# A change to a kernel

A Trainium2 kernel in Tile for eight cores. Each change is traced through the code before it is run; then its result is given, and at the end why.

## The inputs

From the reference program:

~~~python
kernel_name = 'mk_adaln_d1_jaxref_r8_930825'
~~~

The reference program's inputs, by name, type and shape, before any split over the cores:

~~~text
L0_attn_hidden_states: bfloat16 [1, 1024, 512]
L0_attn_wq: bfloat16 [512, 512]
L0_attn_bq: bfloat16 [512]
L0_attn_wk: bfloat16 [512, 512]
L0_attn_bk: bfloat16 [512]
L0_attn_wv: bfloat16 [512, 512]
L0_attn_bv: bfloat16 [512]
L0_attn_wl: bfloat16 [512, 512]
L0_attn_bl: bfloat16 [512]
L0_ffn_gate: bfloat16 [8, 16]
L0_ffn_kernel: bfloat16 [512, 512]
L0_ffn_bias: bfloat16 [512]
L0_ffn_lora_A: bfloat16 [16, 32, 512]
L0_ffn_lora_B: bfloat16 [16, 512, 32]
L0_ffn_lora_A_shared: bfloat16 [32, 512]
L0_ffn_lora_B_shared: bfloat16 [512, 32]
L0_c: bfloat16 [1, 512]
L0_wmod: bfloat16 [512, 3072]
~~~

## The kernel

This version passes the check below.

~~~python
from contextlib import ExitStack
from concourse import bass, mybir, libnrt
from concourse.libnrt import CoreAddress, get_dma_mask_from_physical, logical_to_physical_core_id
BF = mybir.dt.bfloat16
F32 = mybir.dt.float32
ALU = mybir.AluOpType
ACTF = mybir.ActivationFunctionType
AX = mybir.AxisListType
GROUPS = [list(range(8))]
MESH = ("core_a", "core_b", "hbm")
def input_shard_spec():
    return {
        "L0_attn_hidden_states": (None, MESH, None),
        "L0_ffn_gate": (MESH, None),
        "L0_wmod": (None, MESH),
    }
def kernel(tc, ins, outs):
    ins = {k: v[tuple(slice(None) for _ in v.shape)] for k, v in ins.items()}
    with ExitStack() as stack:
        sb = stack.enter_context(tc.sbuf_pool(name="sb", bufs=1))
        banks = {b: stack.enter_context(tc.psum_pool(name="bank" + b, bufs=1)) for b in "ABCDEFGH"}
        stack.enter_context(tc.manual_schedule())
        body(tc, ins, outs[0], sb, banks)
def body(tc, ins, out, sb, banks):
    nc = tc.nc
    V, S, G, PE, SP = nc.vector, nc.scalar, nc.gpsimd, nc.tensor, nc.sync
    qd = [slice(r * 32, (r + 1) * 32) for r in range(4)]
    def t(shape, dt, name):
        return sb.tile(shape, dt, name=name)
    def psum(bank, shape, dt, name):
        return banks[bank].tile(shape, dt, name=name, tag=bank)
    one = nc.const_aps.tensor(1.0, [128, 512], BF)
    S.preload_act_table_set("natural_log_exp_and_others")
    x = t([128, 512], BF, "x")
    c4 = t([128, 4], BF, "c4")
    wm = t([128, 4, 384], BF, "wm")
    w = {n: [t([128, 2, 512], BF, f"w{n}{h}") for h in range(2)] for n in "kqv"}
    kern = t([128, 4, 512], BF, "kern")
    la = t([128, 4, 512], BF, "la")
    lb = t([128, 64, 32], BF, "lb")
    lbs = t([128, 4, 32], BF, "lbs")
    gbc = t([128, 16], BF, "gbc")
    acat = t([128, 512], BF, "acat")
    bcat = t([128, 512], BF, "bcat")
    brow = t([128, 512], BF, "brow")
    def load_w(n, h):
        src = ins["L0_attn_w" + n].rearrange("(c p) i -> p c i", p=128)
        return SP.dma_start(out=w[n][h][:], in_=src[:, 2 * h:2 * h + 2])
    SP.dma_start(out=c4[:], in_=ins["L0_c"][0].rearrange("(p k) -> p k", p=128))
    SP.dma_start(out=wm[:], in_=ins["L0_wmod"].rearrange("(p k) c -> p k c", p=128))
    SP.dma_start(out=gbc[:], in_=ins["L0_ffn_gate"].to_broadcast([128, 16]))
    SP.dma_start(out=x[:], in_=ins["L0_attn_hidden_states"][0])
    load_w("k", 0)
    load_w("k", 1)
    load_w("q", 0)
    V.memset(brow[:], 0.0)
    for i, n in enumerate("kqv"):
        SP.dma_start(out=brow[i:i + 1, :], in_=ins["L0_attn_b" + n][None, :])
    wps = psum("F", [128, 256], F32, "wps")
    def fill(n):
        for _ in range(n):
            PE.matmul(wps[:], one[:, 0:128], one[:, 0:256], start=True, stop=True)
    fill(15)
    ident = t([128, 128], BF, "ident")
    G.memset(ident[:], 0.0)
    G.affine_select(out=ident[:], in_=ident[:], compare_op=ALU.not_equal, fill=1.0, base=0,
                    pattern=[[-1, 128]], channel_multiplier=1)
    qp = t([128, 32, 32], BF, "qp")
    kp = t([128, 32, 32], BF, "kp")
    eps = t([128, 1], F32, "eps")
    nmean = t([128, 128], BF, "nmean")
    s4 = t([128, 4, 32], BF, "s4")
    i32 = t([128, 32], F32, "i32")
    i8 = t([128, 8], F32, "i8")
    m4 = t([128, 4], F32, "m4")
    m16 = t([128, 16], F32, "m16")
    vbd0 = t([128, 2304], BF, "vbd")
    vbd = vbd0[:].rearrange("p (s r t) -> p s r t", s=32, r=4)
    kbd0 = t([128, 4096], BF, "kbd")
    kbd = kbd0[:].rearrange("p (s r t) -> p s r t", s=32, r=4)
    V.memset(eps[:], 1e-5)
    V.memset(s4[:], 0.0)
    V.memset(kp[:, :, 16:32], 0.0)
    V.tensor_reduce(i32[:], ident[:].rearrange("p (r q) -> p q r", q=32), AX.X, ALU.add)
    V.tensor_reduce(m4[:], ident[:].rearrange("p (r q) -> p r q", q=32), AX.X, ALU.add)
    V.tensor_reduce(m16[:], ident[:].rearrange("p (n g) -> p n g", g=8), AX.X, ALU.add)
    V.tensor_reduce(i8[:], ident[:].rearrange("p (n g) -> p g n", g=8), AX.X, ALU.add)
    V.memset(bcat[64:128], 0.0)
    V.memset(acat[64:128], 0.0)
    e4 = t([128, 4], F32, "e4")
    S.activation(e4[:], c4[:], ACTF.Exp, scale=-1.0)
    V.tensor_scalar(e4[:], e4[:], 1.0, None, ALU.add)
    V.reciprocal(e4[:], e4[:])
    V.tensor_tensor(e4[:], e4[:], c4[:], ALU.mult)
    V.tensor_copy(s4[:, :, 0], e4[:])
    V.tensor_tensor(s4[:, :, 1], e4[:], s4[:, :, 0], ALU.subtract)
    S.activation(vbd0[:, 0:2048].rearrange("p (a b) -> p a b", b=512), one.unsqueeze(1).to_broadcast([128, 4, 512]), ACTF.Copy, scale=0.0)
    S.activation(vbd0[:, 2048:2304], one[:, 0:256], ACTF.Copy, scale=0.0)
    V.memset(qp[:, :, 16:32], 0.0)
    pn = t([128, 4], F32, "pn")
    pg = t([128, 1], F32, "pg")
    tmp = t([128, 4, 4], F32, "tmp")
    tmp2 = t([128, 16], F32, "tmp2")
    V.tensor_tensor(tmp[:], gbc[:].rearrange("p (k n) -> p k n", n=4), m4[:].unsqueeze(1).to_broadcast([128, 4, 4]), ALU.mult)
    V.tensor_tensor(tmp2[:], gbc[:], m16[:], ALU.mult)
    V.tensor_reduce(pn[:], tmp[:], AX.X, ALU.add)
    V.tensor_reduce(pg[:], tmp2[:], AX.X, ALU.add)
    mrow_p = psum("A", [96, 128], F32, "mrow_p")
    for k in range(4):
        for c in range(3):
            PE.matmul(mrow_p[c * 32:(c + 1) * 32], s4[:, k], wm[:, k, c * 128:(c + 1) * 128], start=k == 0, stop=k == 3,
                      skip_group_check=True)
    mrow = t([96, 128], BF, "mrow")
    mrow_i = S.activation(mrow[:], mrow_p[:], ACTF.Identity, bias=i32[0:96, 2:3])
    fill(3)
    mall = t([96, 8, 128], BF, "mall")
    def stats(src, name, mid=None):
        st = t([128, 6], F32, "st" + name)
        mv = t([128, 2], F32, "mv" + name)
        rstd = t([128, 1], F32, "rstd" + name)
        V.bn_stats(st[:], src)
        V.bn_aggr(mv[:], st[:])
        S.activation(rstd[:], mv[:, 1:2], ACTF.Ln, bias=eps[:])
        S.activation(rstd[:], rstd[:], ACTF.Exp, scale=-0.5)
        return mv, rstd
    with tc.collective(replica_groups=GROUPS, shared_outs=[mall[:]], sems=1) as cc:
        (rs,) = cc.sems
        inc = cc.remote_dma_broadcast_einops(mall[:], mrow[:], remote_sem=rs, repeat="R p c -> S p R c")
        mv1, rstd1 = stats(x[:], "1")
        cc.wait_inc(rs, inc, acquire=[mall[:]])
    G.memset(kbd0[:].bitcast(F32), 0.0)
    for r in range(4):
        G.memset(vbd[qd[r], :, r, 16], 1.0)
    sync = mybir.DependencyInfo(mybir.DependencyClass.Sync, mybir.DependencyReason.DATA)
    dma = load_w("q", 1)
    tc.add_manual_dep(dma.ins, mrow_i.ins.name, sync, reason="let the exchange go first")
    load_w("v", 0)
    load_w("v", 1)
    SP.dma_start(out=la[:], in_=ins["L0_ffn_lora_A"].rearrange("n r i -> (n r) i").rearrange("(k p) i -> p k i", p=128))
    SP.dma_start(out=acat[32:64, :], in_=ins["L0_ffn_lora_A_shared"])
    SP.dma_start(out=kern[:], in_=ins["L0_ffn_kernel"].rearrange("(k p) o -> p k o", p=128))
    SP.dma_start(out=lbs[:], in_=ins["L0_ffn_lora_B_shared"].rearrange("(p j) r -> p j r", j=4))
    SP.dma_start(out=bcat[64:65, :], in_=ins["L0_ffn_bias"][None, :])
    SP.dma_start(out=lb[:], in_=ins["L0_ffn_lora_B"].rearrange("n (g o) r -> (n g) o r", g=8))
    gsel = t([128, 4, 32], BF, "gsel")
    gsel2 = t([128, 8], BF, "gsel2")
    xh = t([128, 512], BF, "xh")
    sel = t([96, 3, 3], BF, "sel")
    d32 = ident[0:96, 0:96].rearrange("p (c q) -> p c q", q=32)
    V.tensor_tensor(sel[:, 2], d32[:, :, 0], d32[:, :, 1], ALU.add)
    for i in range(2):
        V.tensor_tensor(sel[:, i], sel[:, 2], d32[:, :, 2], ALU.add)
    V.tensor_copy(sel[:, 0, 0:1], sel[:, 2, 0:1])
    V.tensor_copy(sel[:, 1, 2:3], sel[:, 2, 2:3])
    gcol = t([128, 128], BF, "gcol")
    V.memset(gcol[:], 0.0)
    V.tensor_scalar(xh[:], x[:], mv1[:, 0:1], rstd1[:], ALU.subtract, ALU.mult)
    wT = {n: t([128, 4, 512], BF, "wT" + n) for n in "kqv"}
    def transpose_w(n, half, bank, kcs=(0, 1, 2, 3)):
        tp = psum(bank, [128, len(kcs), 2, 128], BF, "tp")
        for i, kc in enumerate(kcs):
            for o in range(2):
                PE.transpose(tp[:, i, o], w[n][half][:, o, kc * 128:(kc + 1) * 128], ident[:])
        dst = wT[n][:].rearrange("p k (h f) -> p k h f", h=2)[:, kcs[0]:kcs[-1] + 1, half]
        return lambda copy: copy(dst, tp[:].rearrange("p k o f -> p k (o f)"))
    transpose_w("k", 0, "B")(S.copy)
    fill(2)
    transpose_w("k", 1, "C", (0, 1))(V.tensor_copy)
    transpose_w("k", 1, "D", (2, 3))(S.copy)
    xt_p = [psum("E", [128, 3, 128], BF, "xt_p"), psum("G", [128, 1, 128], BF, "xt_p")]
    for k in range(4):
        PE.transpose(xt_p[k // 3][:, k % 3], xh[:, k * 128:(k + 1) * 128], ident[:])
    cols_p = psum("A", [128, 24], F32, "cols_p")
    cols = t([128, 24], F32, "cols")
    def columns(rs):
        for r in rs:
            PE.matmul(cols_p[:, 3 * r:3 * r + 3], mall[:, r], sel[:, {1: 0, 2: 1}.get(r % 4, 2)], start=True, stop=True)
    columns((0, 1, 2))
    V.tensor_copy(cols[:, 0:9], cols_p[:, 0:9])
    class Half:
        def __init__(self, n, h, bank):
            self.n, self.cs = n, slice(h * 256, (h + 1) * 256)
            self.p = psum(bank, [128, 256], F32, f"p{n}{h}")
            PE.matmul(self.p[:], ident[:, "kqv".index(n):"kqv".index(n) + 1].to_broadcast([128, 128]), brow[:, self.cs],
                      start=True, stop=False)
        def run(self, lhs, kcs=(0, 1, 3, 2)):
            for kc in kcs:
                PE.matmul(self.p[:], lhs[:, kc], wT[self.n][:, kc, self.cs], start=False, stop=kc == kcs[-1])
    hT = t([128, 4, 128], BF, "hT")
    hTp = t([128, 4, 128], BF, "hTp")
    for k in (0, 1, 2):
        V.tensor_scalar(hT[:, k], xt_p[0][:, k], cols[:, 4 + k:5 + k], cols[:, k:k + 1], ALU.mult, ALU.add)
    for k in (3,):
        S.activation(hT[:, k], xt_p[1][:, 0], ACTF.Identity, scale=cols[:, 4 + k:5 + k], bias=cols[:, k:k + 1])
    for k in range(3):
        G.tensor_scalar(gsel[:, k], i32[:], pn[:, k:k + 1], None, ALU.mult)
    for k in (0, 1, 2, 3):
        G.tensor_copy(hTp[:, k].rearrange("p (c a r) -> p c a r", c=4, a=8),
                      hT[:, k].rearrange("p (r a c) -> p c a r", r=4, a=8))
    evq0 = transpose_w("q", 0, "B")
    kh = [Half("k", 0, "C"), Half("k", 1, "D")]
    columns((3, 4, 5, 6, 7))
    evq0(S.copy)
    sg = t([128, 2, 4], F32, "sg")
    ag = t([128, 2, 4], F32, "ag")
    colb = t([128, 4, 2], BF, "colb")
    graw = cols[:].rearrange("p (j k) -> p j k", k=4)[:, 2:6:3]
    V.tensor_copy(cols[:, 9:24], cols_p[:, 9:24])
    V.tensor_scalar(sg[:], graw, 0.0, 0.5, ALU.is_ge, ALU.subtract)
    V.scalar_tensor_tensor(ag[:], graw, -1.0, graw, ALU.mult, ALU.max)
    V.tensor_copy(colb[:].rearrange("p k j -> p j k"), cols[:, 12:20].rearrange("p (j k) -> p j k", k=4))
    V.scalar_tensor_tensor(gcol[:, 0:8].rearrange("p (j k) -> p j k", k=4), ag[:], 0.25, sg[:], ALU.max, ALU.mult)
    def heads(tile, h):
        return tile[:, h * 16:(h + 1) * 16, 0:16]
    def evac_heads(dst, half, h):
        S.copy(heads(dst, h), half.p[:].rearrange("p (h d) -> p h d", d=16))
    def block_transpose(dst, src, h):
        V.transpose(dst[:, :, h * 16:(h + 1) * 16].rearrange("p s h -> p h s"), src[:, h * 16:(h + 1) * 16])
    kT = t([128, 32, 32], BF, "kT")
    qT = t([128, 32, 32], BF, "qT")
    grow = t([128, 128], BF, "grow")
    def block_diagonal(eng, r, ts=slice(0, 32)):
        eng.tensor_copy(kbd[qd[r], :, r, ts], kT[qd[r], :, ts])
    qh = [Half("q", 0, "H"), None]
    kh[0].run(hT)
    evac_heads(kp, kh[0], 0)
    evq1a = transpose_w("q", 1, "E", (0, 1))
    evq1b = transpose_w("q", 1, "G", (2, 3))
    pv = t([128, 2], BF, "pv")
    evq1a(V.tensor_copy)
    evq1b(S.copy)
    block_transpose(kT, kp, 0)
    block_diagonal(V, 0, slice(0, 16))
    kh[1].run(hT)
    evac_heads(kp, kh[1], 1)
    block_transpose(kT, kp, 1)
    block_diagonal(V, 0, slice(16, 32))
    qh[1] = Half("q", 1, "B")
    qh[0].run(hT)
    evac_heads(qp, qh[0], 0)
    block_transpose(qT, qp, 0)
    G.tensor_scalar(gsel[:, 3], i32[:], pn[:, 3:4], None, ALU.mult)
    for h in range(2):
        for r in (2, 3):
            block_diagonal(G, r, slice(h * 16, (h + 1) * 16))
    G.tensor_scalar(gsel2[:], i8[:], pg[:], None, ALU.mult)
    grow_p = psum("A", [128, 128], BF, "grow_p")
    PE.transpose(grow_p[:], gcol[:], ident[:])
    qh[1].run(hT)
    S.activation(grow[:], grow_p[:], ACTF.Copy, scale=2.0)
    evac_heads(qp, qh[1], 1)
    block_diagonal(V, 1)
    block_transpose(qT, qp, 1)
    V.memset(pv[64:128], 0.0)
    V.memset(pv[64:65, 0:1], 1.0)
    V.memset(nmean[:], -1.0 / (512 * 128))
    evv0 = transpose_w("v", 0, "C")
    def gate_rows(j, bank):
        gp = psum(bank, [128, 512], F32, "gp")
        for k in range(4):
            jk = j * 4 + k
            PE.matmul(gp[:, k * 128:(k + 1) * 128], ident[:, jk:jk + 1].to_broadcast([128, 128]), grow[:], start=True, stop=True)
        gt = t([128, 512], BF, f"gate{j}")
        return gt, lambda: S.copy(gt[:], gp[:])
    gb, evgb = gate_rows(1, "A")
    evv1 = transpose_w("v", 1, "D")
    evv0(S.copy)
    evgb()
    evv1(S.copy)
    kg = t([128, 4, 512], BF, "kg")
    for k in range(4):
        G.tensor_tensor(kg[:, k], kern[:, k], gb[:], ALU.mult)
    vs = t([128, 16, 32], BF, "vs")
    vh = [Half("v", 0, "G"), Half("v", 1, "C")]
    vh[0].run(hTp)
    S.copy(vs[:, :, 0:16], vh[0].p[:].rearrange("p (t d) -> p d t", d=16))
    scs = []
    for b in range(2):
        sc = psum("HB"[b], [128, 4, 4, 32], F32, "sc")
        for a in range(4):
            for c in range(4):
                s32 = (b * 4 + a) * 4 + c
                PE.matmul(sc[c * 32:(c + 1) * 32, a], qT[:, s32], kbd[:, s32], start=a == 0, stop=False,
                          skip_group_check=True)
        scs.append(sc)
    nms = []
    for b in range(2):
        nm = t([128, 16], BF, f"nm{b}")
        V.tensor_reduce(nm[:], scs[b][:].rearrange("p a r t -> p (a r) t"), AX.X, ALU.max, negate=True)
        nms.append(nm)
    Ps = []
    def softmax_exp(b):
        PE.matmul(scs[b][:].rearrange("p a r t -> p (a r) t"), ident[:], nms[b][:].unsqueeze(2).to_broadcast([128, 16, 32]),
                  start=False, stop=True, skip_group_check=True)
        P = t([128, 16, 32], BF, f"P{b}")
        S.activation(P[:], scs[b][:].rearrange("p a r t -> p (a r) t"), ACTF.Exp, scale=0.25)
        Ps.append(P)
    vh[1].run(hTp)
    softmax_exp(0)
    V.tensor_copy(vs[:, :, 16:32], vh[1].p[:].rearrange("p (t d) -> p d t", d=16))
    ga, evga = gate_rows(0, "A")
    softmax_exp(1)
    evga()
    vT = t([128, 32, 16], BF, "vT")
    PT = t([128, 32, 32], BF, "PT")
    V.transpose(vT[:].rearrange("p s d -> p d s"), vs[:])
    V.transpose(PT[:, 0:16], Ps[0][:])
    for r in (3, 2):
        S.copy(vbd[qd[r], :, r, 0:16], vT[qd[r]])
    for r in (0, 1):
        V.tensor_copy(vbd[qd[r], :, r, 0:16], vT[qd[r]])
    V.transpose(PT[:, 16:32], Ps[1][:])
    a_p = psum("E", [32, 512], F32, "a_p")
    for k in range(4):
        PE.matmul(a_p[:], gsel[:, k], la[:, k], start=k == 0, stop=k == 3)
    bs_p = psum("D", [32, 4, 128], BF, "bs_p")
    for j in range(4):
        PE.transpose(bs_p[:, j], lbs[:, j], ident[:])
    S.copy(acat[0:32, :], a_p[:])
    S.copy(bcat[32:64, :].rearrange("r (p j) -> r j p", j=4), bs_p[:])
    bT_p = psum("A", [128, 16, 8], F32, "bT_p")
    for g in range(16):
        PE.matmul(bT_p[:, g], lb[:, 4 * g:4 * g + 4], gsel2[:], start=True, stop=True)
    bv = bcat[0:32, :].rearrange("r (og g c) -> r c g og", og=8, c=4)
    for c in range(4):
        S.copy(bv[:, c], bT_p[qd[c]])
    V.tensor_tensor(bcat[:], bcat[:], gb[:], ALU.mult)
    aT_p = psum("E", [128, 4, 128], BF, "aT_p")
    for k in range(4):
        PE.transpose(aT_p[:, k], acat[:, k * 128:(k + 1) * 128], ident[:])
    aT = t([128, 4, 128], BF, "aT")
    S.copy(aT[:], aT_p[:])
    z_p = psum("G", [128, 512], F32, "z_p")
    u_p = psum("C", [128, 512], F32, "u_p")
    def zu(k):
        PE.matmul(z_p[:], colb[:, k, 0:1].to_broadcast([128, 128]), kg[:, k], start=k == 0, stop=False)
        PE.matmul(u_p[:], colb[:, k, 1:2].to_broadcast([128, 128]), kg[:, k], start=k == 0, stop=False)
    zu(0)
    zu(1)
    p_p = psum("A", [128, 2], F32, "p_p")
    cps = []
    for b in range(2):
        cp = psum("HB"[b], [128, 16, 17], F32, "cp")
        for a in range(4):
            for r in range(4):
                i = (b * 4 + a) * 4 + r
                PE.matmul(cp[r * 32:(r + 1) * 32, a * 4:(a + 1) * 4], PT[:, i], vbd[:, i, :, 0:17], start=True, stop=True,
                          skip_group_check=True)
        cps.append(cp)
    for k in range(4):
        PE.matmul(p_p[:], aT[:, k], colb[:, k], start=k == 0, stop=k == 3)
    S.copy(pv[0:64], p_p[0:64])
    zu(2)
    zu(3)
    cx = t([128, 16, 32], BF, "cx")
    for b in range(2):
        ri = t([128, 16], F32, f"ri{b}")
        V.reciprocal(ri[:], cps[b][:, :, 16])
        V.tensor_tensor(cx[:, :, b * 16:(b + 1) * 16].rearrange("p d s -> p s d"), cps[b][:, :, 0:16],
                        ri[:].unsqueeze(2).to_broadcast([128, 16, 16]), ALU.mult)
    cT = t([128, 32, 16], BF, "cT")
    V.transpose(cT[:].rearrange("p h d -> p d h"), cx[:])
    w2s = t([128, 4, 512], BF, "w2s")
    PE.matmul(z_p[:], pv[:, 0:1].to_broadcast([128, 128]), bcat[:], start=False, stop=True)
    PE.matmul(u_p[:], pv[:, 1:2].to_broadcast([128, 128]), bcat[:], start=False, stop=True)
    z = t([128, 512], F32, "z")
    S.copy(z[:], z_p[:])
    for k in range(4):
        w2p = psum("DAED"[k], [128, 512], F32, "w2p")
        PE.matmul(w2p[:], ident[:], kg[:, k], start=True, stop=False)
        PE.matmul(w2p[:], acat[:, k * 128:(k + 1) * 128], bcat[:], start=False, stop=True)
        S.activation(w2s[:, k], w2p[:], ACTF.Copy, scale=cols[:, 16 + k:17 + k])
    u = t([128, 512], BF, "u")
    S.copy(u[:], u_p[:])
    xz = t([128, 512], F32, "xz")
    G.tensor_tensor(xz[:], z[:], x[:], ALU.add)
    cg = t([128, 512], BF, "cg")
    x2 = t([128, 512], BF, "x2")
    V.tensor_tensor(cg[:], cT[:].rearrange("p h d -> p (h d)"), ga[:], ALU.mult)
    V.tensor_tensor(x2[:], cg[:], x[:], ALU.add)
    xt2 = psum("H", [128, 4, 128], BF, "xt2")
    for k in range(4):
        PE.transpose(xt2[:, k], x2[:, k * 128:(k + 1) * 128], ident[:])
    x2T = t([128, 4, 128], BF, "x2T")
    S.copy(x2T[:], xt2[:])
    mean_p = psum("B", [128, 128], F32, "mean_p")
    for k in range(4):
        PE.matmul(mean_p[:], nmean[:], x2T[:, k], start=k == 0, stop=k == 3)
    mrow2 = t([128, 128], BF, "mrow2")
    mv2, rstd2 = stats(x2[:], "2")
    S.copy(mrow2[:], mean_p[:])
    x2z = t([128, 512], F32, "x2z")
    V.tensor_tensor(x2z[:], cg[:], xz[:], ALU.add)
    mine = [t([128, 256], BF, f"mine{h}") for h in range(2)]
    for h in range(2):
        cs = slice(h * 256, (h + 1) * 256)
        f_p = psum("EG"[h], [128, 256], F32, "f_p")
        for kc in range(4):
            PE.matmul(f_p[:], x2T[:, kc], w2s[:, kc, cs], start=kc == 0, stop=False)
        PE.matmul(f_p[:], mrow2[:], u[:, cs], start=False, stop=True)
        V.scalar_tensor_tensor(mine[h][:], f_p[:], rstd2[:], x2z[:, cs], ALU.mult, ALU.add)
    gather = [kbd0[:, h * 2048:h * 2048 + 1792].rearrange("p (r f) -> p r f", r=7) for h in range(2)]
    pieces = [(0, slice(0, 32)), (0, slice(32, 64)), (0, slice(64, 128)), (1, slice(0, 64)), (1, slice(64, 128))]
    with tc.collective(replica_groups=GROUPS, shared_outs=gather, sems=len(pieces)) as cc:
        for arm in tc.SwitchCoreId(engines=[mybir.EngineType.Pool], n=128):
            rank = arm.logical % 8
            phys = [logical_to_physical_core_id(arm.logical - rank + r, 0) for r in range(8)]
            masks = [0] + [get_dma_mask_from_physical(phys[r], phys[0]) for r in range(1, 8)]
            if rank == 0:
                cc.wait_entry_barrier(synchronizes=gather)
                for (h, q), sem in zip(pieces, cc.sems):
                    cc.wait_inc(sem, sum(m.bit_count() for m in masks), acquire=[gather[h][q]])
            else:
                peer = CoreAddress.from_physical(phys[0])
                for (h, q), sem in zip(pieces, cc.sems):
                    cc.remote_dma(gather[h][q, rank - 1], mine[h][q], remote_sem=sem, pid=peer.pnc,
                                  routing_id=peer.rid, dma_engine_mask=masks[rank])
    dst = out[0, 128:, :].rearrange("(r p) f -> p r f", p=128)
    for h in range(2):
        S.dma_start(out=out[0, 0:128, h * 256:(h + 1) * 256], in_=mine[h][:])
    for h, q in pieces:
        SP.dma_start(out=dst[q, :, h * 256:(h + 1) * 256], in_=gather[h][q])
~~~

## The check

Each version is built for the chip and then run in the instruction-level simulator with its race detector on. The run must end, and the outputs must be finite and agree with the reference within bounds. A version can fail by a data race, a semaphore race, a deadlock, NaN or inf, wrong values, a read of memory that it has not written, or a refusal by the build. The simulator fills memory that was never written with NaN and refuses most reads of bytes that still belong to an earlier tile. Tile gives a tile its slot at its first write; tiles of one tag take their slots in the order in which the code first writes them, while other ready work may be reordered; a deadlock over slots is found when the kernel is built. The race detector takes semaphore waits and drains, with what follows from them, as order. Queue order serves between TensorE's matmuls and transposes, except in the row-tile case below; on another engine it does not order a compute instruction's write after an earlier compute instruction's read, whatever the distance. It also counts as data races, when nothing orders them, two engines on one PSUM bank and 32-partition quadrant, reads included; two matmuls from different row tiles of one tiling mode into one bank and quadrant; and two Pool instructions in which different Q7 cores both read or both write the same 16 partitions, the cores being counted from each operand's start partition. A wait on an engine's compute instruction covers its earlier compute instructions. Most reads of SBUF or PSUM bytes last written under another tensor's name are refused, padding included.

## Change 1, to the kernel above

~~~diff
--- before.py
+++ after.py
@@ -38,7 +38,7 @@
     kern = t([128, 4, 512], BF, "kern")
     la = t([128, 4, 512], BF, "la")
     lb = t([128, 64, 32], BF, "lb")
-    lbs = t([128, 4, 32], BF, "lbs")
+    lbs = t([64, 16, 32], BF, "lbs")
     gbc = t([128, 16], BF, "gbc")
     acat = t([128, 512], BF, "acat")
     bcat = t([128, 512], BF, "bcat")
@@ -97,6 +97,9 @@
     S.activation(vbd0[:, 0:2048].rearrange("p (a b) -> p a b", b=512), one.unsqueeze(1).to_broadcast([128, 4, 512]), ACTF.Copy, scale=0.0)
     S.activation(vbd0[:, 2048:2304], one[:, 0:256], ACTF.Copy, scale=0.0)
     V.memset(qp[:, :, 16:32], 0.0)
+    pv = t([128, 2], BF, "pv")
+    V.memset(pv[64:128], 0.0)
+    V.memset(pv[64:65, 0:1], 1.0)
     pn = t([128, 4], F32, "pn")
     pg = t([128, 1], F32, "pg")
     tmp = t([128, 4, 4], F32, "tmp")
@@ -139,7 +142,7 @@
     SP.dma_start(out=la[:], in_=ins["L0_ffn_lora_A"].rearrange("n r i -> (n r) i").rearrange("(k p) i -> p k i", p=128))
     SP.dma_start(out=acat[32:64, :], in_=ins["L0_ffn_lora_A_shared"])
     SP.dma_start(out=kern[:], in_=ins["L0_ffn_kernel"].rearrange("(k p) o -> p k o", p=128))
-    SP.dma_start(out=lbs[:], in_=ins["L0_ffn_lora_B_shared"].rearrange("(p j) r -> p j r", j=4))
+    SP.dma_start(out=lbs[32:64], in_=ins["L0_ffn_lora_B_shared"].rearrange("(p j) r -> p j r", j=16))
     SP.dma_start(out=bcat[64:65, :], in_=ins["L0_ffn_bias"][None, :])
     SP.dma_start(out=lb[:], in_=ins["L0_ffn_lora_B"].rearrange("n (g o) r -> (n g) o r", g=8))
     gsel = t([128, 4, 32], BF, "gsel")
@@ -227,6 +230,9 @@
     evq1a = transpose_w("q", 1, "E", (0, 1))
     evq1b = transpose_w("q", 1, "G", (2, 3))
     pv = t([128, 2], BF, "pv")
+    aT = t([128, 4, 128], BF, "aT")
+    zu = t([128, 512], BF, "zu")
+    V.memset(aT[:, :, 64:128], 0.0)
     evq1a(V.tensor_copy)
     evq1b(S.copy)
     block_transpose(kT, kp, 0)
@@ -251,9 +257,10 @@
     evac_heads(qp, qh[1], 1)
     block_diagonal(V, 1)
     block_transpose(qT, qp, 1)
-    V.memset(pv[64:128], 0.0)
-    V.memset(pv[64:65, 0:1], 1.0)
-    V.memset(nmean[:], -1.0 / (512 * 128))
+    V.memset(zu[:], 0.0)
+    V.memset(nmean[:], 0.0)
+    V.memset(nmean[:, 1:2], -1.0 / 512)
+    V.transpose(bcat[32:64, :].rearrange("r (p j) -> r j p", j=16), lbs[32:64])
     evv0 = transpose_w("v", 0, "C")
     def gate_rows(j, bank):
         gp = psum(bank, [128, 512], F32, "gp")
@@ -270,10 +277,17 @@
     kg = t([128, 4, 512], BF, "kg")
     for k in range(4):
         G.tensor_tensor(kg[:, k], kern[:, k], gb[:], ALU.mult)
+    ga, evga = gate_rows(0, "E")
+    a_p = psum("A", [32, 512], F32, "a_p")
+    def lora_a(ks):
+        for k in ks:
+            PE.matmul(a_p[:], gsel[:, k], la[:, k], start=k == 0, stop=k == 3)
+    lora_a((0,))
     vs = t([128, 16, 32], BF, "vs")
     vh = [Half("v", 0, "G"), Half("v", 1, "C")]
     vh[0].run(hTp)
     S.copy(vs[:, :, 0:16], vh[0].p[:].rearrange("p (t d) -> p d t", d=16))
+    evga()
     scs = []
     for b in range(2):
         sc = psum("HB"[b], [128, 4, 4, 32], F32, "sc")
@@ -298,46 +312,34 @@
     vh[1].run(hTp)
     softmax_exp(0)
     V.tensor_copy(vs[:, :, 16:32], vh[1].p[:].rearrange("p (t d) -> p d t", d=16))
-    ga, evga = gate_rows(0, "A")
     softmax_exp(1)
-    evga()
     vT = t([128, 32, 16], BF, "vT")
     PT = t([128, 32, 32], BF, "PT")
     V.transpose(vT[:].rearrange("p s d -> p d s"), vs[:])
     V.transpose(PT[:, 0:16], Ps[0][:])
-    for r in (3, 2):
-        S.copy(vbd[qd[r], :, r, 0:16], vT[qd[r]])
-    for r in (0, 1):
+    S.copy(vbd[qd[3], :, 3, 0:16], vT[qd[3]])
+    for r in (0, 1, 2):
         V.tensor_copy(vbd[qd[r], :, r, 0:16], vT[qd[r]])
     V.transpose(PT[:, 16:32], Ps[1][:])
-    a_p = psum("E", [32, 512], F32, "a_p")
-    for k in range(4):
-        PE.matmul(a_p[:], gsel[:, k], la[:, k], start=k == 0, stop=k == 3)
-    bs_p = psum("D", [32, 4, 128], BF, "bs_p")
-    for j in range(4):
-        PE.transpose(bs_p[:, j], lbs[:, j], ident[:])
+    lora_a((1, 2, 3))
     S.copy(acat[0:32, :], a_p[:])
-    S.copy(bcat[32:64, :].rearrange("r (p j) -> r j p", j=4), bs_p[:])
-    bT_p = psum("A", [128, 16, 8], F32, "bT_p")
+    bT_p = psum("D", [128, 16, 8], F32, "bT_p")
     for g in range(16):
         PE.matmul(bT_p[:, g], lb[:, 4 * g:4 * g + 4], gsel2[:], start=True, stop=True)
     bv = bcat[0:32, :].rearrange("r (og g c) -> r c g og", og=8, c=4)
     for c in range(4):
         S.copy(bv[:, c], bT_p[qd[c]])
     V.tensor_tensor(bcat[:], bcat[:], gb[:], ALU.mult)
+    zu_p = psum("G", [2, 512], F32, "zu_p")
+    def zu_part(ks):
+        for k in ks:
+            PE.matmul(zu_p[:], colb[:, k], kg[:, k], start=k == 0, stop=False)
+    zu_part((0, 1, 2))
     aT_p = psum("E", [128, 4, 128], BF, "aT_p")
     for k in range(4):
         PE.transpose(aT_p[:, k], acat[:, k * 128:(k + 1) * 128], ident[:])
-    aT = t([128, 4, 128], BF, "aT")
-    S.copy(aT[:], aT_p[:])
-    z_p = psum("G", [128, 512], F32, "z_p")
-    u_p = psum("C", [128, 512], F32, "u_p")
-    def zu(k):
-        PE.matmul(z_p[:], colb[:, k, 0:1].to_broadcast([128, 128]), kg[:, k], start=k == 0, stop=False)
-        PE.matmul(u_p[:], colb[:, k, 1:2].to_broadcast([128, 128]), kg[:, k], start=k == 0, stop=False)
-    zu(0)
-    zu(1)
-    p_p = psum("A", [128, 2], F32, "p_p")
+    S.copy(aT[:, :, 0:64], aT_p[:, :, 0:64])
+    p_p = psum("C", [128, 2], F32, "p_p")
     cps = []
     for b in range(2):
         cp = psum("HB"[b], [128, 16, 17], F32, "cp")
@@ -347,11 +349,25 @@
                 PE.matmul(cp[r * 32:(r + 1) * 32, a * 4:(a + 1) * 4], PT[:, i], vbd[:, i, :, 0:17], start=True, stop=True,
                           skip_group_check=True)
         cps.append(cp)
+    w2s = t([128, 4, 512], BF, "w2s")
+    def merge(k, bank):
+        w2p = psum(bank, [128, 512], F32, "w2p")
+        PE.matmul(w2p[:], ident[:], kg[:, k], start=True, stop=False)
+        PE.matmul(w2p[:], acat[:, k * 128:(k + 1) * 128], bcat[:], start=False, stop=True)
+        S.activation(w2s[:, k], w2p[:], ACTF.Copy, scale=cols[:, 16 + k:17 + k])
     for k in range(4):
         PE.matmul(p_p[:], aT[:, k], colb[:, k], start=k == 0, stop=k == 3)
     S.copy(pv[0:64], p_p[0:64])
-    zu(2)
-    zu(3)
+    merge(0, "D")
+    zu_part((3,))
+    PE.matmul(zu_p[:], pv[:], bcat[:], start=False, stop=True)
+    merge(1, "E")
+    S.copy(zu[0:2], zu_p[:])
+    merge(2, "A")
+    merge(3, "D")
+    xz_p = psum("C", [128, 512], F32, "xz_p")
+    PE.matmul(xz_p[:], ident[:], x[:], start=True, stop=False)
+    PE.matmul(xz_p[:], ident[:, 0:1].to_broadcast([128, 128]), zu[:], start=False, stop=True)
     cx = t([128, 16, 32], BF, "cx")
     for b in range(2):
         ri = t([128, 16], F32, f"ri{b}")
@@ -360,20 +376,6 @@
                         ri[:].unsqueeze(2).to_broadcast([128, 16, 16]), ALU.mult)
     cT = t([128, 32, 16], BF, "cT")
     V.transpose(cT[:].rearrange("p h d -> p d h"), cx[:])
-    w2s = t([128, 4, 512], BF, "w2s")
-    PE.matmul(z_p[:], pv[:, 0:1].to_broadcast([128, 128]), bcat[:], start=False, stop=True)
-    PE.matmul(u_p[:], pv[:, 1:2].to_broadcast([128, 128]), bcat[:], start=False, stop=True)
-    z = t([128, 512], F32, "z")
-    S.copy(z[:], z_p[:])
-    for k in range(4):
-        w2p = psum("DAED"[k], [128, 512], F32, "w2p")
-        PE.matmul(w2p[:], ident[:], kg[:, k], start=True, stop=False)
-        PE.matmul(w2p[:], acat[:, k * 128:(k + 1) * 128], bcat[:], start=False, stop=True)
-        S.activation(w2s[:, k], w2p[:], ACTF.Copy, scale=cols[:, 16 + k:17 + k])
-    u = t([128, 512], BF, "u")
-    S.copy(u[:], u_p[:])
-    xz = t([128, 512], F32, "xz")
-    G.tensor_tensor(xz[:], z[:], x[:], ALU.add)
     cg = t([128, 512], BF, "cg")
     x2 = t([128, 512], BF, "x2")
     V.tensor_tensor(cg[:], cT[:].rearrange("p h d -> p (h d)"), ga[:], ALU.mult)
@@ -390,14 +392,14 @@
     mv2, rstd2 = stats(x2[:], "2")
     S.copy(mrow2[:], mean_p[:])
     x2z = t([128, 512], F32, "x2z")
-    V.tensor_tensor(x2z[:], cg[:], xz[:], ALU.add)
+    V.tensor_tensor(x2z[:], cg[:], xz_p[:], ALU.add)
     mine = [t([128, 256], BF, f"mine{h}") for h in range(2)]
     for h in range(2):
         cs = slice(h * 256, (h + 1) * 256)
         f_p = psum("EG"[h], [128, 256], F32, "f_p")
         for kc in range(4):
             PE.matmul(f_p[:], x2T[:, kc], w2s[:, kc, cs], start=kc == 0, stop=False)
-        PE.matmul(f_p[:], mrow2[:], u[:, cs], start=False, stop=True)
+        PE.matmul(f_p[:], mrow2[:], zu[:, cs], start=False, stop=True)
         V.scalar_tensor_tensor(mine[h][:], f_p[:], rstd2[:], x2z[:, cs], ALU.mult, ALU.add)
     gather = [kbd0[:, h * 2048:h * 2048 + 1792].rearrange("p (r f) -> p r f", r=7) for h in range(2)]
     pieces = [(0, slice(0, 32)), (0, slice(32, 64)), (0, slice(64, 128)), (1, slice(0, 64)), (1, slice(64, 128))]
~~~

### Trace

1. The diff, hunk by hunk.
 - `lbs` becomes `[64, 16, 32]`, a 1024-byte row.
 - An early `pv = t([128, 2], BF, "pv")` is added with memsets of `pv[64:128]` and `pv[64:65, 0:1]`.
 - The `lbs` load goes to `lbs[32:64]` with `j=16`.
 - After a context line, `pv = t([128, 2], BF, "pv")`, the tiles `aT` and `zu` are added, with a memset of `aT[:, :, 64:128]`.
 - The two late `pv` memsets go. A zu memset, two `nmean` memsets and a `V.transpose` from `lbs` into `bcat[32:64]` come in.
 - `ga` moves earlier, to bank E. `a_p` moves to A, opened by `lora_a((0,))`; `evga()` follows the v evacuation.
 - The vbd copies shift from S to V for r=2. `bs_p` goes and `bT_p` moves to D.
 - `z_p`/`u_p` become `zu_p [2, 512]` in G; `p_p` moves to C.
 - `merge` replaces the w2p loop, on banks D, E, A, D. `xz_p` in C replaces the Pool add.
 - `x2z` reads `xz_p`, and the last matmul reads `zu[:, cs]`.

2. The `lbs` path. The shared B matrix has 512 rows of 32, so `(p j) r` with j=16 gives p=32, filling partitions 32 to 63. Is the transpose placed correctly? Block j=0 takes `lbs[32+p, 0, r]` and writes `bcat[32+r, p*16]`; j=7 writes column p*16+7; j=15 writes p*16+15. Those are the rows p*16+j of the source. VectorE transposes 32×32 blocks, as the Trainium skill's VectorE page states, and input and output start in the same quadrant. Partitions 0 to 31 of `lbs` are unwritten but nothing reads them. Closed.

3. Bank A. The order is `grow_p`, `gp` for gate 1, `a_p`, then `w2p` for k=2. Could the long-open `a_p` group lose its bits to another `start=True`? Between `lora_a((0,))` and `lora_a((1, 2, 3))` the code writes H, B, G and C only; `bT_p` is now in D and gate 0 in E. `gsel[:, 0]` is written by Pool before `hTp`, and `la` arrives by DMA. The group sums k=0..3 in one bank. Closed.

4. Bank E: `tp` for q1, `gp` for gate 0 (evacuated by `evga()`), `aT_p` (read by `S.copy(aT[:, :, 0:64], ...)`), `w2p` for k=1, then `f_p`. Each earlier tile's reader precedes the next first write in the code. Bank D: `tp` for v1 (read by `evv1`), `bT_p` (read by four S copies), `w2p` k=0, `w2p` k=3. No cycle arises there.

5. Bank G: `Half("v", 0, "G")`, then `zu_p`, then `f_p` for h=1. `zu_part((0, 1, 2))` starts it at k=0; `zu_part((3,))` adds, and the `pv` matmul stops it. No other G tile is written between. Bank C: `Half("v", 1, "C")`, read by V into `vs[:, :, 16:32]`, then `p_p`, read by S into `pv[0:64]`, then `xz_p`, read by V in `x2z`. All are sequential.

6. The new row arithmetic. `colb[:, k]` is `[128, 2]`, so `zu_p` row 0 is z and row 1 is u. `zu` is zeroed whole, then `S.copy(zu[0:2], zu_p[:])` fills two rows. `ident[:, 0:1]` broadcast selects row 0 for `xz_p`. `nmean` is nonzero only in column 1, at -1/512, so `mean_p` row 1 holds the negative mean and the other rows are zero; the final matmul therefore picks u. Each of the four k trips adds 128 channels, giving 512. The old value spread the same sum over 128 equal rows. The arithmetic is consistent, and `x2z` has only one PSUM input.

7. `aT`. Columns 64:128 come from `V.memset(aT[:, :, 64:128], 0.0)` and columns 0:64 from S, under one tile named before both. The lhsT `aT[:, k]` is covered for k=0, 2 and 3 alike. Closed.

8. `pv`. Which tile does each line name? The early hunk adds `pv = t([128, 2], BF, "pv")` and the two memsets, binding Python's `pv` to a first tile. The later line `pv = t([128, 2], BF, "pv")`, just above `aT = t([128, 4, 128], BF, "aT")`, is context in the diff and so stays. It rebinds `pv` to a second tile.
 The memsets that formerly followed that second allocation, `V.memset(pv[64:128], 0.0)` and `V.memset(pv[64:65, 0:1], 1.0)`, are removed. After the rebinding, the only write is `S.copy(pv[0:64], p_p[0:64])`, covering partitions 0 to 63.

9. The read of that second tile is `PE.matmul(zu_p[:], pv[:], bcat[:], start=False, stop=True)`, a stationary operand of 128 partitions by 2 columns. Partitions 64 to 127, 4 bytes each, have no write under this tile.
 Does slot sharing rescue it? The pool `sb` has `bufs=1`. If both tiles share the slot of one tag, the first tile is released after its memsets, the second takes the slot at the S copy, and bytes in 64..127 hold values last written under the earlier tile; the check refuses such a read. If they take separate slots, the bytes were never written and hold NaN. Both routes end in a bad read on every schedule.

10. Could the build stop first by a slot deadlock? The first `pv` has only its two memsets as accessors, both ahead of the second tile's first write, so its release depends on nothing later. Repeated names are used elsewhere, as in `"tp"`, though there with an explicit tag. Nothing printed makes the repetition illegal.

11. Remaining places. The vbd copies keep quadrant-aligned operands and cover r=0..3 between S and V. `S.activation(w2s[:, k], ...)` covers k=0..3 through the four merges. The collective and its semaphores are untouched. No earlier fault appears.

12. The single fault is certain: the second `pv` tile is read in partitions 64..127 without a write of its own, at the matmul that closes `zu_p`, before any output is formed. The forecast is a refused read of memory not written under that tile; a refusal of the duplicate name at build, or NaN reported instead, are the lesser possibilities.

Verdict before the run: it reads memory that it has not written, or goes out of bounds (chance of passing: 3 in 100).

### Result

The version read memory that it had not written, or went out of bounds.

~~~text
concourse.bass_interp.WorkerFailure: Worker process crashed during simulation: 1 (exit code 1), 2 (exit code 1), 3 (exit code 1), 4 (exit code 1), 5 (exit code 1), 6 (exit code 1), 7 (exit code 1), 8 (exit code 1)
Worker 1 raised RuntimeError: Attempt to read data for sbuf tensor pv_370 (id: 63) accessed memory that's potentially conflicting with
- pv_203 (line 29, id: 36)
(The other workers' errors are in this exception's `raised`, and on stderr.)
~~~

## Trying a fix

Steps 8 and 9 already found it. The message's pv_370 is the second `pv` tile, bound by the context line above `aT`; pv_203 is the early tile, whose memsets wrote partitions 64 to 127. Deleting the second allocation leaves one tile holding both the memsets and the S copy.

~~~diff
--- before.py
+++ after.py
@@ -230,5 +230,4 @@
     evq1a = transpose_w("q", 1, "E", (0, 1))
     evq1b = transpose_w("q", 1, "G", (2, 3))
-    pv = t([128, 2], BF, "pv")
     aT = t([128, 4, 128], BF, "aT")
     zu = t([128, 512], BF, "zu")
~~~

With one `pv` tile, the matmul that closes `zu_p` reads partitions 64 to 127 from the two early memsets and 0 to 63 from the S copy, all under one name. No new tile, bank or semaphore comes in. What remains is the risk of a fault hidden behind the first: the VectorE transpose from `lbs` through a strided view of `bcat`, the bank orders of E and C, or the rounding of z to BF in `zu`. Chance of passing: 85 in 100.

The patched version passed the check.

The pass confirms that one `pv` tile, with both memsets and the S copy, covers the whole read, and that no other fault the check can see was hidden behind it; the patched version was not run on a chip. The patch cures the fault. It adds no wait and gives up nothing of the change: the early memsets stay. No other tile that the change moves, such as `aT` or `w2s`, keeps a second allocation.

## Why change 1 failed

The deciding rule comes from the check: most reads of bytes last written under another tensor's name are refused, this matmul's among them, and writes to one tile do not count for another that carries the same Python name. Before the change there was a single `pv` allocation, with both memsets and the S copy after it, so the matmuls on `pv[:, 0:1]` and `pv[:, 1:2]` read only bytes written under that tile.

On a chip (not run) the outcome of the failing version is unclear. If the second tile has exactly the first one's address and nothing wrote there between, the matmul would find the intended 0 and 1.

The trace in hindsight. Steps 8 and 9 decided it, and they hold. Step 9 left two routes open, bytes shared with the first tile or bytes never written; the message, which reports a conflict with the earlier tile, settles for shared bytes. Step 10's doubt, a build refusal of the repeated name or a slot deadlock, is settled too: simulation started. The patched version's pass also bears out the verdicts of steps 2 to 7 as far as the check goes.

Recounted, 16 × 32 elements of `lbs` in 2 bytes are 1024 bytes, 512 rows over j=16 give 32 partitions, and partitions 64 to 127 of `pv` hold 4 bytes each.

To carry over. When a change moves a tile's allocation and memsets earlier, check that the old allocation line is gone: a second one under the same Python name makes a new tile, and the moved memsets do not count for its reads.
